# A change to a kernel

A Trainium2 kernel in raw Bass. Each change is traced through the code before it is run; then its result is given, and at the end why.

## The inputs

The reference program's inputs, by name, type and shape:

~~~text
L0_attn_x: float32 [16, 512, 128]
L0_attn_W_in: float32 [128, 512]
L0_attn_W_xp: float32 [256, 129]
L0_attn_W_B: float32 [64, 256]
L0_attn_W_C: float32 [64, 256]
L0_attn_W_out: float32 [256, 128]
L0_attn_D: float32 [256]
L0_attn_A_log: float32 []
L0_ffn_Wg: float32 [8, 128]
L0_ffn_ln_scale: float32 [8, 128]
L0_ffn_ln_bias: float32 [8, 128]
L0_ffn_W1: float32 [8, 128, 32]
L0_ffn_b1: float32 [8, 32]
L0_ffn_W2: float32 [8, 32, 128]
L0_ffn_b2: float32 [8, 128]
L1_attn_Wq: float32 [1024, 128]
L1_attn_Wk: float32 [1024, 128]
L1_attn_Wv: float32 [128, 128]
L1_attn_Wdl: float32 [192, 128]
L1_attn_Wdt: float32 [16, 128]
L1_attn_Wout: float32 [128, 128]
L1_attn_A_log: float32 [16]
L1_attn_dt_bias: float32 [16]
L1_attn_Lp: float32 [16, 12]
L1_attn_ln_g: float32 [128]
L1_attn_ln_b: float32 [128]
L1_ffn_wf: float32 [128, 128]
L1_ffn_uf: float32 [128, 128]
L1_ffn_bf: float32 [128]
L1_ffn_wi: float32 [128, 128]
L1_ffn_ui: float32 [128, 128]
L1_ffn_bi: float32 [128]
L1_ffn_wc: float32 [128, 128]
L1_ffn_uc: float32 [128, 128]
L1_ffn_bc: float32 [128]
L1_ffn_wo: float32 [128, 128]
L1_ffn_uo: float32 [128, 128]
L1_ffn_bo: float32 [128]
L1_ffn_in_c: float32 [128]
~~~

## The kernel

This version passes the check below. Parts that the changes do not touch are left out, as marked.

~~~python
import numpy as np
B, T, D = 16, 512, 128
TILES = T // 128
INNER, STATE = 256, 64
E, HID = 8, 32
H, HS, HD = 16, 64, 8
LEVELS = 10
CHUNK = 32
NODES = 32
EPS = 1e-5
BIG = 1e30
def _weight_columns():
# ... lines 13 to 31 left out
def build(nc, x, weights, consts, out):
# ... lines 33 to 39 left out
    with ExitStack() as ctx:
        def sb(name, cols, dt=fp32, rows=128):
            return ctx.enter_context(nc.sbuf_tensor(name, [rows, cols], dt))
# ... lines 43 to 49 left out
        def w(name, a=0, b=None, rows=128):
            at, width = wat[name]
            t = W if at < kept else gx
            at -= 0 if at < kept else kept
            return t[0:rows, at + a:at + (width if b is None else b)]
        def k(name, a=0, b=None, rows=128):
            at, width = cat[name]
            return K[0:rows, at + a:at + (width if b is None else b)]
# ... lines 58 to 66 left out
        expert_b = sb("expert_b", E * HID, bf16, 32)
# ... lines 68 to 71 left out
        mv0 = sb("mv0", TILES * 2)
        sm0 = sb("sm0", 8 * TILES)
# ... lines 74 to 76 left out
        xhT = sb("xhT", T)
        sp0 = sb("sp0", T)
        decay0 = sb("decay0", T)
# ... lines 80 to 87 left out
        mask_b = sb("mask_b", T, bf16, 32)
        oh_b = sb("oh_b", T, bf16, 32)
# ... lines 90 to 96 stand in the diff
        vdw = sb("vdw", TILES * VDW)
        lam = sb("lam", TILES * 160)
        dts = sb("dts", 10 * 64)
        cgC = sb("cgC", T, fp32, 16)
        cgt = sb("cgt", 64)
# ... lines 102 to 106 left out
        pair = sb("pair", TILES * 512)
        nodesT = sb("nodesT", TILES * 512)
        self_lam = sb("self_lam", TILES * 512)
        vp = sb("vp", 2048)
        nodes = vp
        vbd = sb("vbd", TILES * 512)
        rs = sb("rs", 2048)
        ms = sb("ms", 2048)
        yt, ytT, ob = rs[:, 0:T], rs[:, T:2 * T], rs[:, 2 * T:3 * T]
        tf, ti, tg = nodesT[:, 0:T], nodesT[:, T:2 * T], nodesT[:, 2 * T:3 * T]
        ym = sb("ym", 2 * 512)
        lv = sb("lv", 512)
        lvs = sb("lvs", 128)
        c2 = sb("c2", T)
        hx_dram = nc.dram_tensor("hx_scratch", (B, 128, T), fp32, kind="Internal").ap()
        res_dram = nc.dram_tensor("res_scratch", (B, 128, T), fp32, kind="Internal").ap()
        res = sb("res", T)
        WQ, WK = w("Wq"), w("Wk")
        P0 = [psum(f"p0_{n}") for n in range(3)]
        P1 = [psum(f"p1_{n}") for n in range(5)]
        names = """loaded folded setup_ps setup_ev setup_done
# ... lines 128 to 132 left out
            st1_ready mv1_ready ln1_ready r1_ready xn1_ready x1T_ps x1T_ready vdw_ps vdw_ready hx_stored
            lam_steps lam_ready dt_in dt_act dt_steps g_ready gT_ps cgC_ready cgT_ps cgt_ready cgc_ps
            lev_diff lev_neg e4_ready alpha_steps beta_ready vp_ready r_ps r_copied m_ps m_copied
# ... lines 136 to 142 stand in the diff
            return not (isinstance(i, int) and i == 0 and n == 0)
        def tile(t, n, width=128):
            return t[:, n * width:(n + 1) * width]
        def view(ap, spec, **sizes):
            return ap.rearrange(spec, **sizes)
        def spread(ap, shape):
            return ap.broadcast_to(shape)
# ... lines 150 to 159 left out
        def _(sp):
# ... lines 161 to 179 left out
            def stages(i, j):
                if j is not None:
                    load_x(j)
                if i is not None:
                    store_hx(i)
                    store_res(i)
            def after():
# ... lines 187 to 204 left out
        def _(pe):
            def before():
# ... lines 207 to 228 left out
                for g in range(4):
                    for n, (lhs, rhs) in enumerate(((WQ, WK), (WK, WQ))):
                        bank = (P1[3], P1[4])[n] if g % 2 == 0 else (P0[2], P0[1])[n]
# ... lines 232 to 240 left out
            def turn_x(j):
# ... lines 242 to 247 left out
                if later(j):
                    pe.wait_ge(R["g1_ready"], j)
# ... lines 250 to 253 left out
            def logits(j):
                if later(j):
                    pe.wait_ge(R["x1_ready"], j)
                pe.wait_ge(R["xnT_ready"], j + 1)
                pe.matmul(P0[2][0:32, :], w("WgT"), xnT[:, :], start=True, stop=True).then_inc(R["logit_ps"], 1)
                pe.matmul(P0[0][:, :], Mdelta[:, :], xnT[:, :], start=True, stop=True).then_inc(R["delta_ps"], 1)
# ... lines 260 to 282 stand in the diff
                    pe.wait_ge(R[name], j + 1)
                for n in range(TILES):
                    o, t = tile(P0[2], n), slice(128 * n, 128 * n + 128)
                    pe.matmul(o, y[:, t], w("Wout0", 0, D), start=True, stop=False)
                    pe.matmul(o, y[:, 128 * n + T:128 * n + T + 128], w("Wout0", D), start=False, stop=False)
                    pe.matmul(o, gelu[:, t], w("W2", 0, D), start=False, stop=False)
# ... lines 289 to 315 stand in the diff
                pe.wait_ge(R["gx_copied"], 16 * i + 13)
                pe.wait_ge(R["g_ready"], i + 1)
# ... lines 318 to 321 left out
            def sums_to_tokens(i):
                pe.wait_ge(R["loaded"], 48)
# ... lines 324 to 334 left out
            def left_halves(i):
                pe.wait_ge(R["vp_ready"], i + 1)
                for n in range(TILES):
# ... lines 338 to 341 left out
                    bank = P1[(3 + n) % 5]
# ... lines 343 to 347 left out
                    pe.matmul(bank[:, 0:cols], tile(xn1, n), vp[:, at:at + cols], start=True, stop=True)\
                        .then_inc(R["r_ps"], 1)
            def node_matrices(i):
                pe.wait_ge(R["r_copied"], 4 * i + 4)
                pe.wait_ge(R["lev_diff"], i + 1)
                for g in range(4):
                    bank = P1[(2 + g) % 5]
                    for a in range(4):
                        h = 4 * g + a
                        mm = pe.matmul(bank[:, 120 * a:120 * a + 120], tile(GT, h),
                                       view(rs[:, 0:1920], "p (n c) -> p n c", c=128)[:, :, HD * h:HD * h + HD],
                                       start=True, stop=True)
# ... lines 360 to 366 stand in the diff
                for c in range(4):
                    mm = pe.matmul(P1[1][32 * c:32 * c + 32, :], x1T[:, 128 * n + 32 * c:128 * n + 32 * c + 32],
                                   view(gx[:, :], "p (h t) -> p h t", h=H)[:, :, 128 * n + 32 * c:128 * n + 32 * c + 32],
# ... lines 370 to 375 stand in the diff
                    pe.wait_ge(R["dlam_ready"], 4 * i + n)
                pe.matmul(P1[2][:, :], k("left"), tile(nodesT, n, 512), start=True, stop=False)
# ... lines 378 to 384 stand in the diff
                for c in range(2):
                    pe.matmul(bank[64 * c:64 * c + 64, 0:128], x1T[:, 128 * n + 64 * c:128 * n + 64 * c + 64],
                              node(4 * n + c), start=True, stop=True)
                full = [4 * n + 2] + [[], [3], [7], [11, 7]][n]
                for a, m in enumerate(full):
# ... lines 390 to 397 stand in the diff
                    at = 512 * n + 128 * g
# ... lines 399 to 405 stand in the diff
                    mm = pe.matmul(P1[4][32 * c:32 * c + 32, 0:128], k("sum_heads"),
# ... lines 407 to 458 stand in the diff
                for n in range(TILES):
                    mm = pe.matmul(tile(P1[0], n), tile(c2, n), w("uo"), start=True, stop=True)
                mm.then_inc(R["cp_ps"], 1)
            schedule(pe, stages, before, after)
        @block.scalar
        def _(act):
            def logs():
                act.preload_act_table_set("natural_log_exp_and_others")
            def gelus():
                act.preload_act_table_set("gelu_and_others")
            def before():
# ... lines 470 to 478 left out
                act.activation(Mdelta[:, :], P1[1][:, 0:128], ACT.Copy).then_inc(R["setup_ev"], 1)
                act.wait_ge(R["setup_ps"], 4)
                act.activation(MB[:, :], P1[2][:, 0:256], ACT.Copy).then_inc(R["setup_ev"], 1)
                act.activation(MC[:, :], P1[2][:, 256:512], ACT.Copy).then_inc(R["setup_ev"], 1)
                act.mul(w("uo"), w("uo"), 0.5).then_inc(R["setup_ev"], 1)
                for g in range(4):
                    for n, dst in enumerate((G, GT)):
                        bank = (P1[3], P1[4])[n] if g % 2 == 0 else (P0[2], P0[1])[n]
                        act.wait_ge(R["setup_ps"], 5 + 2 * g + n)
                        act.activation(tile(dst, g, 512), bank[:, :], ACT.Copy, scale=HS ** -0.5)\
                            .then_inc(R["setup_ev"], 1)
                act.wait_ge(R["setup_ev"], 14)
# ... lines 491 to 502 stand in the diff
                if later(j):
                    act.wait_ge(R["z1_ps"], j)
                act.wait_ge(R["xnT_ps"], j + 1)
                act.activation(xnT[:, :], P0[0][:, :], ACT.Copy).then_inc(R["xnT_ready"], 1)
                if later(j):
                    act.wait_ge(R["u1_ps"], j)
                act.wait_ge(R["xhT_ps"], j + 1)
                act.activation(xhT[:, :], P0[1][:, :], ACT.Copy).then_inc(R["xhT_ready"], 1)
            def delta(j):
# ... lines 512 to 521 left out
            def xi_copy(j):
                if later(j):
                    act.wait_ge(R["yd1_ready"], j)
                for q, bank in ((0, 1), (1, 2)):
                    act.wait_ge(R[f"xi{q}_ps"], j + 1)
                    act.activation(tile(xi, q, T), P0[bank][:, :], ACT.Copy).then_inc(R[f"xi{q}_ready"], 1)
            def gates0(j):
                for q, bank in ((0, 1), (1, 2)):
                    if later(j):
                        act.wait_ge(R[f"y{q}_ready"], j)
                    act.wait_ge(R[f"z{q}_ps"], j + 1)
                    act.activation(tile(th, q, T), P0[bank][:, :], ACT.Tanh, scale=0.5).then_inc(R[f"th{q}_ready"], 1)
                if later(j):
                    act.wait_ge(R["out0_ps"], j)
                for q in range(2):
# ... lines 537 to 551 stand in the diff
                if later(i):
                    act.wait_ge(R["vbd_ready"], 4 * i)
                if later(i):
                    act.wait_ge(R["vp_ready"], i)
                if later(i):
# ... lines 557 to 563 stand in the diff
                        if later(i):
                            act.wait_ge(R["s_ps"], 4 * i)
                    act.wait_ge(R["gx_ps"], 16 * i + h + 1)
                    act.activation(tile(gx, h, T), P1[h % 5][:, :], ACT.Copy).then_inc(R["gx_copied"], 1)
            def gate_logs(i):
                act.wait_ge(R["dt_in"], i + 1)
                act.activation(dts[:, 64:128], dts[:, 0:64], ACT.Abs).then_inc(R["dt_act"], 1)
                act.wait_ge(R["dt_act"], 3 * i + 1)
                act.activation(dts[:, 128:192], dts[:, 64:128], ACT.Exp, scale=-1.0).then_inc(R["dt_act"], 1)
                act.wait_ge(R["dt_act"], 3 * i + 2)
                act.activation(dts[:, 192:256], dts[:, 128:192], ACT.Ln, bias=1.0).then_inc(R["dt_act"], 1)
            def lam_logs(i):
# ... lines 576 to 589 left out
            def level_decay(i):
                act.wait_ge(R["lev_neg"], i + 1)
                act.activation(e4[:, :], lev[:, :], ACT.Exp).then_inc(R["e4_ready"], 1)
            def pair_decay(i):
                act.wait_ge(R["diff_min"], i + 1)
                act.activation(pair[:, :], pair[:, :], ACT.Exp).then_inc(R["decay_ready"], 1)
            def left_halves(i):
                if later(i):
                    act.wait_ge(R["m_ps"], 4 * i)
                for n in range(TILES):
                    cols = 384 if n == 3 else 512
                    act.wait_ge(R["r_ps"], 4 * i + n + 1)
                    act.activation(rs[:, 512 * n:512 * n + cols], P1[(3 + n) % 5][:, 0:cols], ACT.Copy)\
                        .then_inc(R["r_copied"], 1)
            def node_matrices(i):
                if later(i):
                    act.wait_ge(R["lev_ps"], 4 * i)
                for g in range(4):
                    act.wait_ge(R["m_ps"], 4 * i + g + 1)
                    src = view(P1[(2 + g) % 5][:, 0:480], "p (a n e) -> p a n e", a=4, e=HD)
                    dst = view(ms[:, 0:1920], "p (n g a e) -> p g a n e", g=4, a=4, e=HD)[:, g]
                    for a in range(4):
                        cp = act.activation(dst[:, a], src[:, a], ACT.Copy)
                    cp.then_inc(R["m_copied"], 1)
            def project_out(i):
                act.wait_ge(R["ytT_ps"], i + 1)
                act.activation(ytT[:, :], P1[1][:, :], ACT.Copy).then_inc(R["ytT_ready"], 1)
            def recurrence(i):
# ... lines 618 to 659 stand in the diff
            def before():
                dve.wait_ge(R["loaded"], 48)
# ... lines 662 to 686 left out
                step(dve.tensor_scalar(w("gates_c"), w("gates_c"), 0.5, None, ALU.mult))
                step(dve.tensor_scalar(w("gate_b", 0, 2), w("gate_b", 0, 2), 0.5, None, ALU.mult))
# ... lines 689 to 693 left out
            def stats(src, st, mv, st_ready, mv_ready, i):
                for n in range(TILES):
                    last = dve.bn_stats(st[:, 6 * n:6 * n + 6], tile(src, n))
                last.then_inc(R[st_ready], 1)
                dve.wait_ge(R["loaded"], 48)
                dve.wait_ge(R[st_ready], i + 1)
                for n in range(TILES):
                    last = dve.bn_aggr(mv[:, 2 * n:2 * n + 2], st[:, 6 * n:6 * n + 6])
                last.then_inc(R[mv_ready], 1)
            def normalise(dst, src, mv, r):
                for n in range(TILES):
                    last = dve.tensor_scalar(tile(dst, n), tile(src, n), mv[:, 2 * n:2 * n + 1], r[:, n:n + 1],
                                             ALU.subtract, ALU.mult)
                return last
            def norm0(j):
# ... lines 709 to 753 left out
            def delta(j):
                dve.wait_ge(R["sp0_steps"], 3 * j + 3)
                if later(j):
                    dve.wait_ge(R["h1_ready"], j)
                dve.scalar_tensor_tensor(decay0[:, :], P0[0][:, :], 0.0, sp0[:, :], ALU.max, ALU.add)\
                    .then_inc(R["delta_ready"], 1)
# ... lines 760 to 781 left out
            def gates0(j):
# ... lines 783 to 791 left out
            def sum0(j):
                dve.wait_ge(R["out0_ps"], j + 1)
                if later(j):
                    dve.wait_ge(R["res_init"], j)
                dve.tensor_tensor(x1[:, :], P0[2][:, :], xin[:, :], ALU.add).then_inc(R["x1_ready"], 1)
            def norm1(i):
                dve.wait_ge(R["x1_ready"], i + 1)
# ... lines 799 to 806 stand in the diff
                c = lambda n: dts[:, 64 * n:64 * n + 64]
                heads = lambda ap: view(ap, "p (k h) -> p k h", k=TILES)
                dve.wait_ge(R["vdw_ready"], 4 * i + 4)
                dve.tensor_tensor(heads(c(0)), view(vdw[:, :], "p (k c) -> p k c", k=TILES)[:, :, 288:304],
                                  spread(w("dtb").unsqueeze(1), [128, TILES, H]), ALU.add).then_inc(R["dt_in"], 1)
                dve.wait_ge(R["dt_act"], 3 * i + 2)
                dve.tensor_scalar(c(4), c(2), 1.0, 1.0, ALU.add, ALU.subtract).then_inc(R["dt_steps"], 1)
                dve.wait_ge(R["dt_act"], 3 * i + 3)
                dve.wait_ge(R["dt_steps"], 6 * i + 1)
                dve.scalar_tensor_tensor(c(5), c(4), 0.0, c(4), ALU.is_equal, ALU.add).then_inc(R["dt_steps"], 1)
# ... lines 817 to 833 left out
            def node_rows(i):
# ... lines 835 to 849 left out
                if later(i):
                    dve.wait_ge(R["c_ready"], i)
                dve.transpose(nodesT[:, :], nodes[:, :]).then_inc(R["nodesT_ready"], 1)
            def sums(i):
                dve.wait_ge(R["gT_ps"], i + 1)
                dve.tensor_tensor_scan(cgC[:, :], ones[:, :], P1[1][0:16, :], 0.0, ALU.mult, ALU.add)\
                    .then_inc(R["cgC_ready"], 1)
                dve.wait_ge(R["cgT_ps"], i + 1)
# ... lines 858 to 868 stand in the diff
                dve.tensor_tensor(view(lev[:, 0:128], "p (a m) -> p a m", a=2), view(P[:, 64:192], "p (a m) -> p a m", a=2),
                                  spread(cgt[:, :].unsqueeze(1), [128, 2, 64]), ALU.subtract)
# ... lines 871 to 873 left out
                dve.tensor_tensor(view(lev[:, 192:256], "p (a h) -> p a h", a=TILES),
                                  spread(P[:, 224:240].unsqueeze(1), [128, TILES, H]),
                                  view(cgt[:, :], "p (a h) -> p a h", a=TILES), ALU.subtract).then_inc(R["lev_diff"], 1)
# ... lines 877 to 888 left out
                e = view(e4[:, :], "p (l k h) -> p k l h", l=4, k=TILES)
                if later(i):
# ... lines 891 to 900 stand in the diff
                dve.tensor_tensor(tile(pair, n, 512), tile(pair, n, 512), P1[2][:, :], ALU.mult)\
                    .then_inc(R["dlam_ready"], 1)
                dve.wait_ge(R["s_ps"], 4 * i + n + 1)
                dve.wait_ge(R["dlam_ready"], 4 * i + n + 1)
                dve.tensor_tensor(tile(pair, n, 512), tile(pair, n, 512), P1[1][:, :], ALU.mult)\
                    .then_inc(R["w_ready"], 1)
            def level_sum(i, n):
                dve.wait_ge(R["lev_ps"], 4 * i + n + 1)
# ... lines 909 to 920 left out
            def own_heads(i, n):
                dve.wait_ge(R["y1_ps"], 4 * i + n + 1)
                if later(i, n // 2):
                    dve.wait_ge(R["y2_ps"], 4 * i + n - 1)
                dve.tensor_tensor(view(tile(ym, n % 2, 512), "p (m a e) -> p m a e", m=16, a=4),
                                  view(P1[3][:, :], "p (m a e) -> p m a e", m=16, a=4),
                                  spread(k("own_head").unsqueeze(1).unsqueeze(3), [128, 16, 4, HD]), ALU.mult)\
                    .then_inc(R["ym_ready"], 1)
            def tile_sum(i, n):
                dve.wait_ge(R["y2_ps"], 4 * i + n + 1)
                dve.wait_ge(R["levsum_ready"], 4 * i + n + 1)
                if n == 0:
                    if later(i):
                        dve.wait_ge(R["ytT_ps"], i)
                dve.tensor_tensor(tile(yt, n), lvs[:, :], P1[4][:, 0:128], ALU.add).then_inc(R["yt_ready"], 1)
            def norm2(i):
# ... lines 937 to 947 stand in the diff
                    dve.wait_ge(R["c_ready"], i)
                dve.scalar_tensor_tensor(tf[:, :], tf[:, :], 1.0, c2[:, :], ALU.add, ALU.mult).then_inc(R["fa_ready"], 1)
                dve.wait_ge(R["tg_ready"], i + 1)
                dve.wait_ge(R["ti_ready"], i + 1)
                dve.scalar_tensor_tensor(ti[:, :], ti[:, :], 1.0, tg[:, :], ALU.add, ALU.mult).then_inc(R["ib_ready"], 1)
                dve.wait_ge(R["fa_ready"], i + 1)
                dve.wait_ge(R["ib_ready"], i + 1)
                dve.wait_ge(R["g_ps"], i + 1)
# ... lines 956 to 986 stand in the diff
                                  spread(w("bo").unsqueeze(1), [128, TILES, D]), ALU.add).then_inc(R["cp_ready"], 1)
                dve.wait_ge(R["cp_ready"], 1)
                def add_tanh(b):
                    dve.wait_ge(R["fin_tanh"], b + 1)
                    t = tile(y, b % 2, T)
                    dve.tensor_tensor(t, t, tile(gelu, b % 2, T), ALU.add).then_inc(R["fin_add"], 1)
                for b in range(B):
                    dve.wait_ge(R[f"fin_loaded{b % 2}"], 32 * (b // 2 + 1))
                    t = tile(gelu, b % 2, T)
                    dve.tensor_tensor(t, t, xi[:, 0:T], ALU.add).then_inc(R["fin_sum"], 1)
                    if b >= 1:
                        add_tanh(b - 1)
                add_tanh(B - 1)
# ... lines 1000 to 1026 stand in the diff
                    bt = view(beta[:, 80 * n:80 * n + 80], "p (s h) -> p s h", h=H)
                    for slot, count in runs:
                        last = pool.tensor_tensor(view(vp[:, at:at + 128 * count], "p (s h e) -> p s h e", s=count, e=HD),
                                                  spread(v.unsqueeze(1), [128, count, H, HD]),
                                                  spread(bt[:, slot:slot + count].unsqueeze(3), [128, count, H, HD]),
# ... lines 1032 to 1050 stand in the diff
    return a.reshape(n, rows, -1).transpose(1, 0, 2).reshape(rows, -1)
def _pack(columns, parts):
# ... lines 1053 to 1141 left out
~~~

## The check

Each version is built for the chip and then run in the instruction-level simulator with its race detector on. The run must end, and the outputs must be finite and agree with the reference within bounds. A version can fail by a data race, a semaphore race, a deadlock, NaN or inf, wrong values, a read of memory that it has not written, or a refusal by the build. The simulator fills memory that was never written with NaN and refuses most reads of bytes that still belong to an earlier tile. The race detector takes semaphore waits and drains, with what follows from them, as order. Queue order serves between TensorE's matmuls and transposes, except in the row-tile case below; on another engine it does not order a compute instruction's write after an earlier compute instruction's read, whatever the distance. It also counts as data races, when nothing orders them, two engines on one PSUM bank and 32-partition quadrant, reads included; two matmuls from different row tiles of one tiling mode into one bank and quadrant; and two Pool instructions in which different Q7 cores both read or both write the same 16 partitions, the cores being counted from each operand's start partition. A wait on an engine's compute instruction covers its earlier compute instructions. Most reads of SBUF or PSUM bytes last written under another tensor's name are refused, padding included.

## Change 1, to the kernel above

~~~diff
--- before.py
+++ after.py
@@ -90,7 +90,11 @@
         x1 = sb("x1", T)
         st1 = sb("st1", TILES * 6)
         mv1 = sb("mv1", TILES * 2)
-        sm1 = sb("sm1", 4 * TILES)
+        sm1 = sb("sm1", 2 * TILES)
+        st2 = sb("st2", TILES * 6)
+        mv2 = sb("mv2", TILES * 2)
+        sm2 = sb("sm2", 2 * TILES)
+        skip = sb("skip", T)
         xn1 = sb("xn1", T)
         x1T = sb("x1T", T)
         VDW = 432
@@ -136,7 +140,7 @@
             gx_ps gx_copied cgrow_ready diff_ready diff_min decay_ready nodes_ready nodesT_ready self_ready
             s_ps lam_ps dlam_ready w_ready vbd_ready y1_ps ym_ready y2_ps lev_ps lev_ready levsum_ready
             yt_ready ytT_ps ytT_ready wo_ps ob_ready st2_ready mv2_ready ln2_ready r2_ready n_ready
-            res_init ng_ready res_ready res_stored f_ps i_ps g_ps tf_ready ti_ready tg_ready fa_ready ib_ready c_ready
+            res_init skip_ready ng_ready res_ready res_stored f_ps i_ps g_ps tf_ready ti_ready tg_ready fa_ready ib_ready c_ready
             cp_ps cp_ready fin_loaded0 fin_loaded1 fin_sum fin_tanh fin_add fin_stored""".split()
         R = {n: sem(n) for n in names}
         def later(i, n=0):
@@ -260,23 +264,34 @@
             def project(j, bank, free, value, lhs, done):
                 pe.wait_ge(R[free], value)
                 pe.matmul(P0[bank][:, :], lhs, xnT[:, :], start=True, stop=True).then_inc(R[done], 1)
-            def scan_in(j):
+            def scan_xb(j):
                 project(j, 1, "xhT_ready", j + 1, w("Win", 0, 128), "xi0_ps")
                 project(j, 2, "top1_steps", 7 * j + 1, w("Win", 128, 256), "xi1_ps")
                 project(j, 0, "delta_ready", j + 1, MB[:, 0:128], "b0_ps")
                 project(j, 1, "xi0_ready", j + 1, MB[:, 128:256], "b1_ps")
+            def scan_c(j):
                 project(j, 2, "xi1_ready", j + 1, MC[:, 0:128], "c0_ps")
                 project(j, 0, "bx0_ready", j + 1, MC[:, 128:256], "c1_ps")
-            def gate_in(j):
-                project(j, 1, "bx1_ready", j + 1, w("Win", 256, 384), "z0_ps")
-                project(j, 2, "ch0_ready", j + 1, w("Win", 384, 512), "z1_ps")
+            def gate_z(j):
+                if later(j):
+                    project(j, 1, "tf_ready", j, w("Win", 256, 384), "z0_ps")
+                    project(j, 2, "ti_ready", j, w("Win", 384, 512), "z1_ps")
+                else:
+                    project(j, 1, "bx1_ready", 1, w("Win", 256, 384), "z0_ps")
+                    project(j, 2, "ch0_ready", 1, w("Win", 384, 512), "z1_ps")
+            def gate_u(j):
                 pe.wait_ge(R["top1_steps"], 7 * j + 7)
-                for q, bank, free, done in ((0, 0, "ch1_ready", "u0_ps"), (1, 1, "sz0_ready", "u1_ps")):
-                    pe.wait_ge(R[free], j + 1)
-                    pe.matmul(P0[bank][:, :], expert_b[0:8, 128 * q:128 * q + 128], mask_b[0:8, :],
+                for q in range(2):
+                    if q == 1:
+                        pe.wait_ge(R["sz0_ready"], j + 1)
+                    elif later(j):
+                        pe.wait_ge(R["tg_ready"], j)
+                    else:
+                        pe.wait_ge(R["ch1_ready"], 1)
+                    pe.matmul(P0[q][:, :], expert_b[0:8, 128 * q:128 * q + 128], mask_b[0:8, :],
                               start=True, stop=False)
-                    pe.matmul(P0[bank][:, :], w("W1", 128 * q, 128 * q + 128), xhT[:, :],
-                              start=False, stop=True).then_inc(R[done], 1)
+                    pe.matmul(P0[q][:, :], w("W1", 128 * q, 128 * q + 128), xhT[:, :],
+                              start=False, stop=True).then_inc(R[f"u{q}_ps"], 1)
             def out0(j):
                 pe.wait_ge(R["sz1_ready"], j + 1)
                 for name in ("y0_ready", "y1_ready", "g0_ready", "g1_ready"):
@@ -289,27 +304,28 @@
                     pe.matmul(o, gelu[:, 128 * n + T:128 * n + T + 128], w("W2", D), start=False, stop=False)
                     mm = pe.matmul(o, oh_b[0:24, t], b2_b[0:24, :], start=False, stop=True)
                 mm.then_inc(R["out0_ps"], 1)
-            def turn_x1(i):
-                if later(i):
-                    pe.wait_ge(R["lev_ready"], 4 * i)
-                pe.wait_ge(R["xn1_ready"], i + 1)
+            def turn_x1(j):
+                if later(j):
+                    pe.wait_ge(R["lev_ready"], 4 * j)
+                pe.wait_ge(R["xn1_ready"], j + 1)
                 for n in range(TILES):
                     mm = pe.transpose(tile(P1[0], n), tile(xn1, n), ident)
                 mm.then_inc(R["x1T_ps"], 1)
-            def values(i):
-                pe.wait_ge(R["x1T_ready"], i + 1)
-                for n, free in enumerate(("ob_ready", "tf_ready", "ti_ready", "tg_ready")):
-                    if later(i):
-                        pe.wait_ge(R[free], i)
-                    pe.matmul(P1[1 + n][:, 0:VDW], tile(x1T, n), w("Wvdw"), start=True, stop=True)\
+            def values(j):
+                pe.wait_ge(R["x1T_ready"], j + 1)
+                for n, free in enumerate(("dlam_ready", "ym_ready", "yt_ready", "x1T_ready")):
+                    if n < 3 and later(j):
+                        pe.wait_ge(R[free], 4 * j)
+                    pe.matmul(P1[(2 + n) % 5][:, 0:VDW], tile(x1T, n), w("Wvdw"), start=True, stop=True)\
                         .then_inc(R["vdw_ps"], 1)
             def heads(i, a, b):
                 for h in range(a, b):
                     if h == 0:
-                        pe.wait_ge(R["x1T_ready"], i + 1)
-                    elif h < 5:
-                        pe.wait_ge(R["vdw_ready"], 4 * i + h)
-                    else:
+                        pe.wait_ge(R["vdw_ready"], 4 * i + 4)
+                    elif h == 1:
+                        if later(i):
+                            pe.wait_ge(R["ob_ready"], i)
+                    elif h >= 5:
                         pe.wait_ge(R["gx_copied"], 16 * i + h - 4)
                     pe.matmul(P1[h % 5][:, :], tile(G, h), x1T[:, :], start=True, stop=True).then_inc(R["gx_ps"], 1)
             def gates_to_rows(i):
@@ -360,7 +376,7 @@
                     mm.then_inc(R["m_ps"], 1)
             def pairs(i, n):
                 if n == 0:
-                    pe.wait_ge(R["m_copied"], 4 * i + 4)
+                    pe.wait_ge(R["r_copied"], 4 * i + 4)
                     pe.wait_ge(R["gx_copied"], 16 * i + 16)
                 else:
                     pe.wait_ge(R["w_ready"], 4 * i + n)
@@ -370,6 +386,7 @@
                                    start=True, stop=True)
                 mm.then_inc(R["s_ps"], 1)
                 if n == 0:
+                    pe.wait_ge(R["m_copied"], 4 * i + 1)
                     pe.wait_ge(R["nodesT_ready"], i + 1)
                     pe.wait_ge(R["self_ready"], i + 1)
                 else:
@@ -378,7 +395,7 @@
                 pe.matmul(P1[2][:, :], ident, tile(self_lam, n, 512), start=False, stop=True).then_inc(R["lam_ps"], 1)
             def levels(i, n):
                 pe.wait_ge(R["m_copied"], 4 * i + 4)
-                if later(i, n):
+                if n > 0:
                     pe.wait_ge(R["lev_ready"], 4 * i + n)
                 node = lambda a: tile(ms, a)
                 bank = P1[0]
@@ -390,8 +407,9 @@
                     mm = pe.matmul(bank[:, 128 * (a + 1):128 * (a + 2)], tile(x1T, n), node(m), start=True, stop=True)
                 mm.then_inc(R["lev_ps"], 1)
             def chunk_values(i, n):
-                if later(i, n):
+                if n > 0:
                     pe.wait_ge(R["ym_ready"], 4 * i + n)
+                pe.wait_ge(R["m_copied"], 4 * i + 4)
                 pe.wait_ge(R["w_ready"], 4 * i + n + 1)
                 pe.wait_ge(R["vbd_ready"], 4 * i + n + 1)
                 for g in range(4):
@@ -399,7 +417,7 @@
                     mm = pe.matmul(tile(P1[3], g), pair[:, at:at + 128], vbd[:, at:at + 128], start=True, stop=True)
                 mm.then_inc(R["y1_ps"], 1)
             def chunk_sums(i, n):
-                if later(i, n):
+                if n > 0:
                     pe.wait_ge(R["yt_ready"], 4 * i + n)
                 pe.wait_ge(R["ym_ready"], 4 * i + n + 1)
                 for c in range(4):
@@ -407,52 +425,82 @@
                                    view(tile(ym, n % 2, 512), "p (g c v) -> p g c v", g=4, c=4)[:, :, c, :],
                                    start=True, stop=True)
                 mm.then_inc(R["y2_ps"], 1)
-            def project_out(i):
+            def turn_out(i):
                 pe.wait_ge(R["w_ready"], 4 * i + 4)
                 pe.wait_ge(R["yt_ready"], 4 * i + 4)
                 for n in range(TILES):
                     mm = pe.transpose(tile(P1[1], n), tile(yt, n), ident)
                 mm.then_inc(R["ytT_ps"], 1)
+            def project_out(i):
                 pe.wait_ge(R["ytT_ready"], i + 1)
                 for n in range(TILES):
                     mm = pe.matmul(tile(P1[1], n), tile(ytT, n), w("WoutT"), start=True, stop=True)
                 mm.then_inc(R["wo_ps"], 1)
-            def recurrence(i):
+            def recurrence(i, j):
                 if later(i):
                     pe.wait_ge(R["c_ready"], i)
-                for n, (free, value, done) in enumerate((("dlam_ready", 4 * i + 4, "f_ps"), ("ym_ready", 4 * i + 4, "i_ps"),
-                                                         ("yt_ready", 4 * i + 4, "g_ps"))):
-                    pe.wait_ge(R[free], value)
-                    pe.matmul(P1[2 + n][:, :], w("gates_x", 128 * n, 128 * n + 128), x1T[:, :], start=True, stop=False)
-                    pe.matmul(P1[2 + n][:, :], w("gates_c", 128 * n, 128 * n + 128), c2[:, :],
+                for n, (bank, free, done) in enumerate(((1, "bx1_ready", "f_ps"), (2, "ch0_ready", "i_ps"),
+                                                        (0, "ch1_ready", "g_ps"))):
+                    if j is not None:
+                        pe.wait_ge(R[free], j + 1)
+                    else:
+                        pe.wait_ge(R[("g1_ready", "x1_ready", "g0_ready")[n]], B)
+                    pe.matmul(P0[bank][:, :], w("gates_x", 128 * n, 128 * n + 128), x1T[:, :], start=True, stop=False)
+                    pe.matmul(P0[bank][:, :], w("gates_c", 128 * n, 128 * n + 128), c2[:, :],
                               start=False, stop=True).then_inc(R[done], 1)
             def stages(i, j):
                 if i is not None:
-                    turn_x1(i)
-                    values(i)
                     heads(i, 0, 8)
                 if j is not None:
                     turn_x(j)
+                if i is not None:
+                    heads(i, 8, H)
+                if j is not None:
                     logits(j)
                 if i is not None:
-                    heads(i, 8, H)
                     gates_to_rows(i)
+                if j is not None:
+                    scan_xb(j)
+                if i is not None:
                     sums_to_tokens(i)
                 if j is not None:
-                    scan_in(j)
+                    scan_c(j)
                 if i is not None:
                     left_halves(i)
                     node_matrices(i)
-                    for n in range(TILES):
-                        pairs(i, n)
-                        levels(i, n)
-                        chunk_values(i, n)
-                        chunk_sums(i, n)
+                    pairs(i, 0)
+                    levels(i, 0)
+                    recurrence(i, j)
+                    chunk_values(i, 0)
+                    pairs(i, 1)
+                    chunk_sums(i, 0)
+                    levels(i, 1)
+                if j is not None:
+                    gate_z(j)
+                if i is not None:
+                    chunk_values(i, 1)
+                    pairs(i, 2)
+                    chunk_sums(i, 1)
+                    levels(i, 2)
+                if j is not None:
+                    gate_u(j)
+                if i is not None:
+                    chunk_values(i, 2)
+                    pairs(i, 3)
+                    chunk_sums(i, 2)
+                    levels(i, 3)
+                if j is not None:
+                    out0(j)
+                if i is not None:
+                    chunk_values(i, 3)
+                    chunk_sums(i, 3)
+                    turn_out(i)
+                if j is not None:
+                    turn_x1(j)
+                if i is not None:
                     project_out(i)
-                    recurrence(i)
-                if j is not None:
-                    gate_in(j)
-                    out0(j)
+                if j is not None:
+                    values(j)
             def after():
                 pe.wait_ge(R["c_ready"], B)
                 pe.wait_ge(R["lev_ready"], 4 * B)
@@ -491,12 +539,12 @@
                 act.mul(neg_a0[:, :], neg_a0[:, :], -1.0).then_inc(R["setup_done"], 1)
             def rstd0(j):
                 act.wait_ge(R["mv0_ready"], j + 1)
-                act.activation(sm0[:, 0:4], view(mv0[:, :], "p (k s) -> p k s", s=2)[:, :, 1], ACT.Ln, bias=EPS_COL)\
+                act.activation(sm0[:, 0:4], view(mv0[:, :], "p (k s) -> p k s", s=2)[:, :, 1], ACT.Ln, bias=EPS)\
                     .then_inc(R["ln0_steps"], 1)
                 act.wait_ge(R["ln0_steps"], 2 * j + 1)
                 act.activation(sm0[:, 4:8], sm0[:, 0:4], ACT.Exp, scale=-0.5).then_inc(R["r0_ready"], 1)
                 act.wait_ge(R["vr_steps"], 2 * j + 2)
-                act.activation(sm0[:, 16:20], sm0[:, 12:16], ACT.Ln, bias=EPS_COL).then_inc(R["ln0_steps"], 1)
+                act.activation(sm0[:, 16:20], sm0[:, 12:16], ACT.Ln, bias=EPS).then_inc(R["ln0_steps"], 1)
                 act.wait_ge(R["ln0_steps"], 2 * j + 2)
                 act.activation(sm0[:, 20:24], sm0[:, 16:20], ACT.Exp, scale=-0.5).then_inc(R["q0_ready"], 1)
             def turned(j):
@@ -537,15 +585,16 @@
                     act.wait_ge(R[f"u{q}_ps"], j + 1)
                     act.activation(tile(gelu, q, T), P0[q][:, :], ACT.Gelu, bias=bias_u[:, q:q + 1])\
                         .then_inc(R[f"g{q}_ready"], 1)
-            def rstd(i, mv, ready, ln, done):
+            def rstd(i, mv, sm, ready, ln, done):
                 act.wait_ge(R[ready], i + 1)
-                act.activation(sm1[:, 0:4], view(mv, "p (k s) -> p k s", s=2)[:, :, 1], ACT.Ln, bias=EPS_COL)\
+                act.activation(sm[:, 0:4], view(mv, "p (k s) -> p k s", s=2)[:, :, 1], ACT.Ln, bias=EPS)\
                     .then_inc(R[ln], 1)
                 act.wait_ge(R[ln], i + 1)
-                act.activation(sm1[:, 4:8], sm1[:, 0:4], ACT.Exp, scale=-0.5).then_inc(R[done], 1)
+                act.activation(sm[:, 4:8], sm[:, 0:4], ACT.Exp, scale=-0.5).then_inc(R[done], 1)
             def turned1(i):
                 if later(i):
                     act.wait_ge(R["g_ps"], i)
+                    act.wait_ge(R["lev_ps"], 4 * i)
                 act.wait_ge(R["x1T_ps"], i + 1)
                 act.activation(x1T[:, :], P1[0][:, :], ACT.Copy).then_inc(R["x1T_ready"], 1)
             def values(i):
@@ -557,7 +606,8 @@
                     act.wait_ge(R["hx_stored"], 16 * i)
                 for n in range(TILES):
                     act.wait_ge(R["vdw_ps"], 4 * i + n + 1)
-                    act.activation(tile(vdw, n, VDW), P1[1 + n][:, 0:VDW], ACT.Copy).then_inc(R["vdw_ready"], 1)
+                    act.activation(tile(vdw, n, VDW), P1[(2 + n) % 5][:, 0:VDW], ACT.Copy)\
+                        .then_inc(R["vdw_ready"], 1)
             def heads(i, a, b):
                 for h in range(a, b):
                     if h == 0:
@@ -618,42 +668,50 @@
                 for n, (ps, dst, done, scale) in enumerate((("f_ps", tf, "tf_ready", 0.5), ("i_ps", ti, "ti_ready", 0.5),
                                                             ("g_ps", tg, "tg_ready", 1.0))):
                     act.wait_ge(R[ps], i + 1)
-                    act.activation(dst[:, :], P1[2 + n][:, :], ACT.Tanh, bias=w("gate_b", n, n + 1), scale=scale)\
+                    act.activation(dst[:, :], P0[(1 + n) % 3][:, :], ACT.Tanh, bias=w("gate_b", n, n + 1), scale=scale)\
                         .then_inc(R[done], 1)
             def stages(i, j):
+                if i is not None:
+                    gate_logs(i)
+                    heads(i, 0, 4)
+                    lam_logs(i)
+                    heads(i, 4, 8)
+                if j is not None:
+                    rstd0(j)
+                if i is not None:
+                    heads(i, 8, 12)
+                if j is not None:
+                    turned(j)
+                if i is not None:
+                    heads(i, 12, H)
+                if j is not None:
+                    delta(j)
+                    xi_copy(j)
+                if i is not None:
+                    level_decay(i)
+                    left_halves(i)
+                    pair_decay(i)
+                    node_matrices(i)
+                gelus()
+                if i is not None:
+                    recurrence(i)
+                if j is not None:
+                    gates0(j)
                 logs()
-                if i is not None:
-                    rstd(i, mv1[:, :], "mv1_ready", "ln1_ready", "r1_ready")
-                    turned1(i)
-                    values(i)
-                    gate_logs(i)
-                    lam_logs(i)
-                    heads(i, 0, 8)
-                if j is not None:
-                    rstd0(j)
-                    turned(j)
-                    delta(j)
-                if i is not None:
-                    heads(i, 8, H)
-                if j is not None:
-                    xi_copy(j)
-                if i is not None:
-                    level_decay(i)
-                    pair_decay(i)
-                    left_halves(i)
-                    node_matrices(i)
+                if j is not None:
+                    rstd(j, mv1[:, :], sm1, "mv1_ready", "ln1_ready", "r1_ready")
+                if i is not None:
                     project_out(i)
-                    rstd(i, mv1[:, :], "mv2_ready", "ln2_ready", "r2_ready")
+                if j is not None:
+                    turned1(j)
+                    values(j)
+                if i is not None:
+                    rstd(i, mv2[:, :], sm2, "mv2_ready", "ln2_ready", "r2_ready")
+            def after():
                 gelus()
-                if i is not None:
-                    recurrence(i)
-                if j is not None:
-                    gates0(j)
-            def after():
                 for b in range(B):
                     act.wait_ge(R["fin_sum"], b + 1)
                     act.activation(tile(gelu, b % 2, T), tile(gelu, b % 2, T), ACT.Tanh).then_inc(R["fin_tanh"], 1)
-            EPS_COL = EPS
             schedule(act, stages, before, after)
         @block.vector
         def _(dve):
@@ -799,8 +857,7 @@
                 stats(x1, st1, mv1, "st1_ready", "mv1_ready", i)
                 dve.wait_ge(R["r1_ready"], i + 1)
                 if later(i):
-                    dve.wait_ge(R["ob_ready"], i)
-                if later(i):
+                    dve.wait_ge(R["skip_ready"], i)
                     dve.wait_ge(R["r_ps"], 4 * i)
                 normalise(xn1, x1, mv1, sm1[:, 4:8]).then_inc(R["xn1_ready"], 1)
             def gates1(i):
@@ -858,11 +915,6 @@
                 if later(i):
                     dve.wait_ge(R["diff_ready"], i)
                 dve.tensor_copy(cgt[:, :], P1[2][:, 0:64]).then_inc(R["cgt_ready"], 1)
-                dve.wait_ge(R["cgt_ready"], i + 1)
-                if later(i):
-                    dve.wait_ge(R["y1_ps"], 4 * i)
-                dve.transpose(view(pair[:, :], "p (m t) -> p m t", t=CHUNK), spread(cgt[:, :].unsqueeze(2), [128, 64, CHUNK]))\
-                    .then_inc(R["cgrow_ready"], 1)
             def level_factors(i):
                 dve.wait_ge(R["cgc_ps"], i + 1)
                 P = P1[2]
@@ -891,10 +943,19 @@
                     dve.wait_ge(R["vp_ready"], i)
                 dve.tensor_tensor(bt[:, :, 0:2], spread(e[:, :, 0:1], [128, TILES, 2, H]), bm[:, :, 0:2], ALU.mult)
                 dve.tensor_tensor(bt[:, :, 2:5], e[:, :, 1:4], bm[:, :, 2:5], ALU.mult).then_inc(R["beta_ready"], 1)
-            def pair_min(i):
+            def pair_exponents(i):
+                dve.wait_ge(R["cgt_ready"], i + 1)
+                if later(i):
+                    dve.wait_ge(R["y1_ps"], 4 * i)
+                dve.transpose(view(pair[:, :], "p (m t) -> p m t", t=CHUNK), spread(cgt[:, :].unsqueeze(2), [128, 64, CHUNK]))\
+                    .then_inc(R["cgrow_ready"], 1)
+                pw = view(pair[:, :], "p (m t) -> p m t", t=CHUNK)
+                dve.wait_ge(R["cgrow_ready"], i + 1)
+                dve.tensor_tensor(pw, pw, spread(cgt[:, :].unsqueeze(2), [128, 64, CHUNK]), ALU.subtract)\
+                    .then_inc(R["diff_ready"], 1)
                 dve.wait_ge(R["diff_ready"], i + 1)
                 dve.tensor_scalar(pair[:, :], pair[:, :], 0.0, None, ALU.min).then_inc(R["diff_min"], 1)
-            def decay_lam(i, n):
+            def pair_weights(i, n):
                 if n == 0:
                     dve.wait_ge(R["decay_ready"], i + 1)
                 dve.wait_ge(R["lam_ps"], 4 * i + n + 1)
@@ -937,11 +998,11 @@
                 dve.wait_ge(R["wo_ps"], i + 1)
                 if later(i):
                     dve.wait_ge(R["ng_ready"], i)
-                dve.tensor_tensor(ob[:, :], P1[1][:, :], xn1[:, :], ALU.add).then_inc(R["ob_ready"], 1)
+                dve.tensor_tensor(ob[:, :], P1[1][:, :], skip[:, :], ALU.add).then_inc(R["ob_ready"], 1)
                 dve.wait_ge(R["ob_ready"], i + 1)
-                stats(ob, st1, mv1, "st2_ready", "mv2_ready", i)
+                stats(ob, st2, mv2, "st2_ready", "mv2_ready", i)
                 dve.wait_ge(R["r2_ready"], i + 1)
-                normalise(ob, ob, mv1, sm1[:, 4:8]).then_inc(R["n_ready"], 1)
+                normalise(ob, ob, mv2, sm2[:, 4:8]).then_inc(R["n_ready"], 1)
             def recurrence(i):
                 dve.wait_ge(R["tf_ready"], i + 1)
                 if later(i):
@@ -956,31 +1017,49 @@
                 dve.scalar_tensor_tensor(c2[:, :], tf[:, :], 0.5, ti[:, :], ALU.mult, ALU.add).then_inc(R["c_ready"], 1)
             def stages(i, j):
                 if i is not None:
-                    norm1(i)
                     gates1(i)
+                if j is not None:
+                    norm0(j)
+                if i is not None:
                     lam_sum(i)
                     node_rows(i)
                 if j is not None:
-                    norm0(j)
                     top1(j)
                     delta(j)
                 if i is not None:
                     sums(i)
                     level_factors(i)
-                    pair_min(i)
+                    pair_exponents(i)
                 if j is not None:
                     scans(j)
                 if i is not None:
-                    for n in range(TILES):
-                        decay_lam(i, n)
-                        level_sum(i, n)
-                        own_heads(i, n)
-                        tile_sum(i, n)
+                    pair_weights(i, 0)
+                    level_sum(i, 0)
+                    own_heads(i, 0)
+                    pair_weights(i, 1)
+                    tile_sum(i, 0)
+                    recurrence(i)
+                    level_sum(i, 1)
+                    own_heads(i, 1)
+                    pair_weights(i, 2)
+                    tile_sum(i, 1)
+                if j is not None:
+                    gates0(j)
+                if i is not None:
+                    level_sum(i, 2)
+                    own_heads(i, 2)
+                    pair_weights(i, 3)
+                    tile_sum(i, 2)
+                    level_sum(i, 3)
+                if j is not None:
+                    sum0(j)
+                if i is not None:
+                    own_heads(i, 3)
+                    tile_sum(i, 3)
+                if j is not None:
+                    norm1(j)
+                if i is not None:
                     norm2(i)
-                    recurrence(i)
-                if j is not None:
-                    gates0(j)
-                    sum0(j)
             def after():
                 dve.wait_ge(R["cp_ps"], 1)
                 dve.tensor_tensor(view(xi[:, 0:T], "p (k d) -> p k d", d=D), view(P1[0][:, :], "p (k d) -> p k d", d=D),
@@ -1000,27 +1079,32 @@
             schedule(dve, stages, before, after)
         @block.gpsimd
         def _(pool):
-            def stages(i, j):
-                if i is None:
-                    return
-                pool.wait_ge(R["x1_ready"], i + 1)
-                if later(i):
-                    pool.wait_ge(R["res_stored"], 16 * i)
+            def residual(j):
+                pool.wait_ge(R["x1_ready"], j + 1)
+                if later(j):
+                    pool.wait_ge(R["res_stored"], 16 * j)
                 pool.tensor_tensor(view(res[:, :], "p (k d) -> p k d", d=D), view(x1[:, :], "p (k d) -> p k d", d=D),
                                    spread(w("lnbias").unsqueeze(1), [128, TILES, D]), ALU.add).then_inc(R["res_init"], 1)
+            def own_values(i):
+                pool.wait_ge(R["vdw_ready"], 4 * i + 4)
+                if later(i):
+                    pool.wait_ge(R["y1_ps"], 4 * i)
+                for n in range(TILES):
+                    v = view(vdw[:, VDW * n:VDW * n + 128], "p (g v) -> p g v", g=4)
+                    pool.tensor_tensor(view(tile(vbd, n, 512), "p (g c v) -> p g c v", g=4, c=4),
+                                       spread(v.unsqueeze(2), [128, 4, 4, 32]),
+                                       spread(k("own_chunk").unsqueeze(1).unsqueeze(3), [128, 4, 4, 32]), ALU.mult)\
+                        .then_inc(R["vbd_ready"], 1)
+            def own_level(i):
                 pool.wait_ge(R["lam_ready"], i + 1)
                 if later(i):
                     pool.wait_ge(R["lam_ps"], 4 * i)
                 pool.tensor_tensor(view(self_lam[:, :], "p (m t) -> p m t", t=CHUNK),
                                    spread(view(lam[:, :], "p (m l) -> p m l", l=LEVELS)[:, :, 0:1], [128, 64, CHUNK]),
                                    spread(k("diag").unsqueeze(1), [128, 64, CHUNK]), ALU.mult).then_inc(R["self_ready"], 1)
-                pool.wait_ge(R["cgrow_ready"], i + 1)
-                pw = view(pair[:, :], "p (m t) -> p m t", t=CHUNK)
-                pool.tensor_tensor(pw, pw, spread(cgt[:, :].unsqueeze(2), [128, 64, CHUNK]), ALU.subtract)\
-                    .then_inc(R["diff_ready"], 1)
+            def level_values(i):
+                pool.wait_ge(R["nodesT_ready"], i + 1)
                 pool.wait_ge(R["beta_ready"], i + 1)
-                if later(i):
-                    pool.wait_ge(R["r_ps"], 4 * i)
                 at = 0
                 for n, runs in enumerate((((0, 5),), ((0, 3), (4, 1)), ((0, 4),), ((0, 3),))):
                     v = view(vdw[:, VDW * n:VDW * n + 128], "p (h e) -> p h e", e=HD)
@@ -1032,19 +1116,28 @@
                                                   ALU.mult)
                         at += 128 * count
                 last.then_inc(R["vp_ready"], 1)
-                if later(i):
-                    pool.wait_ge(R["y1_ps"], 4 * i)
-                for n in range(TILES):
-                    v = view(vdw[:, VDW * n:VDW * n + 128], "p (g v) -> p g v", g=4)
-                    pool.tensor_tensor(view(tile(vbd, n, 512), "p (g c v) -> p g c v", g=4, c=4),
-                                       spread(v.unsqueeze(2), [128, 4, 4, 32]),
-                                       spread(k("own_chunk").unsqueeze(1).unsqueeze(3), [128, 4, 4, 32]), ALU.mult)\
-                        .then_inc(R["vbd_ready"], 1)
+            def keep_skip(i):
+                pool.wait_ge(R["loaded"], 48)
+                if later(i):
+                    pool.wait_ge(R["ob_ready"], i)
+                pool.tensor_copy(skip[:, :], xn1[:, :]).then_inc(R["skip_ready"], 1)
+            def finish(i):
                 pool.wait_ge(R["n_ready"], i + 1)
                 pool.tensor_tensor(view(ob[:, :], "p (k d) -> p k d", d=D), view(ob[:, :], "p (k d) -> p k d", d=D),
                                    spread(w("lng").unsqueeze(1), [128, TILES, D]), ALU.mult).then_inc(R["ng_ready"], 1)
                 pool.wait_ge(R["ng_ready"], i + 1)
                 pool.tensor_tensor(res[:, :], res[:, :], ob[:, :], ALU.add).then_inc(R["res_ready"], 1)
+            def stages(i, j):
+                if i is None:
+                    residual(j)
+                    return
+                own_values(i)
+                own_level(i)
+                keep_skip(i)
+                level_values(i)
+                finish(i)
+                if j is not None:
+                    residual(j)
             schedule(pool, stages, lambda: None, lambda: None)
 def _columns_of(a, rows=128):
     n = a.shape[0] // rows
~~~

### Trace

1. The hunks in the diff's order.
- Allocations: `sm1` shrinks to 8 columns; `st2`, `mv2`, `sm2`, `skip` are new.
- Semaphore `skip_ready` is added.
- PE stage 0: `scan_in` and `gate_in` split into four parts. `z`/`u` now wait on `tf_ready`, `ti_ready`, `tg_ready`.
- PE `turn_x1`/`values` move to index j; the `vdw` banks become P1[2], P1[3], P1[4], P1[0]. `heads` waits change.
- PE `pairs`, `levels`, `chunk_values`, `chunk_sums`: waits change. `project_out` is split.
- PE `recurrence` moves from P1[2..4] to P0[1], P0[2], P0[0], and in `stages` from after all tiles to between tile 0 and tile 1.
- ACT: `rstd` takes `sm`, `turned1` gains `lev_ps`, banks follow, `recurrence` runs straight after `node_matrices`.
- DVE: the transpose and subtraction of `pair` join in `pair_exponents`; `norm2` uses `skip`, `st2`, `mv2`, `sm2`; the stages interleave.
- Pool: split into functions, with `keep_skip` new.

2. New small buffers. `st2` is written by `bn_stats` and read after `st2_ready`. `mv2` is read by ACT after `mv2_ready`, and `sm2[:, 4:8]` by DVE after `r2_ready`. `sm1` is used only at 0:4 and 4:8, inside 8 columns. First reads follow writes. Growth is 24+8+8+512-8 = 544 fp32 columns, 2176 bytes per partition; the full total cannot be formed.

3. `skip`. Does the Pool copy see `xn1` of trip i? `own_values(i)` waits `vdw_ready` 4i+4, which follows `x1T_ready` i+1, `x1T_ps` i+1 and `xn1_ready` i+1. The next `norm1(1)` waits `skip_ready` 1 and `r_ps` 4 before writing `xn1`. The next copy waits `ob_ready` i. DVE's read in `norm2(i)` follows `wo_ps` i+1, which leads back through `vp_ready` i+1, issued after the copy on Pool. Closed both ways.

4. `x1T`. `turned1(1)` waits `g_ps` 1 and `lev_ps` 4. The pair reads precede `lev_ps` 4 on PE, and the gate reads precede `g_ps` 1. Closed.

5. `rs` and its slices. For i=1, `left_halves(1)` on ACT overwrites `yt`, `ytT`, `ob` of trip 0. It waits `r_ps`, which needs `vp_ready` 2, and Pool issues that after `finish(0)`, whose last op reads `ob`. A wait on an engine's compute instruction covers its earlier compute instructions, so this closes. The PE reads of `ytT` are earlier on PE.

6. P1 banks. Right-half products `r` use 3, 4, 0, 1; `m` uses 2, 3, 4, 0. `pairs(i,0)` writes P1[1] after `r_copied` 4i+4 and P1[2] after `m_copied` 4i+1, the copy of group 0 from P1[2]. `chunk_values` and `levels` wait `m_copied` 4i+4. Tile 3 of `vdw` goes to P1[0] after `x1T_ready`. `heads` 0 waits `vdw_ready` 4i+4. Closed.

7. P0 banks. For (i,j)=(0,1), `f` takes P0[1] after `bx1_ready` 2, `i` takes P0[2] after `ch0_ready` 2, `g` takes P0[0] after `ch1_ready` 2. Then `z0` waits `tf_ready` 1, `z1` waits `ti_ready` 1, `u0` waits `tg_ready` 1. On the last trip `g1_ready`, `x1_ready`, `g0_ready` at 16 free the banks. The counts agree.

8. Does the interleaving deadlock? PE `recurrence(0,1)` needs the scans, which DVE does before `pair_weights(0,0)`. ACT then runs the tanh group without needing tile 1. PE `gate_u` needs `sz0_ready`, issued on DVE after `tile_sum(i,1)`, whose PE producer `chunk_sums(i,1)` precedes `gate_u`. PE `turn_x1(j)` precedes `project_out(i)`, while ACT `rstd(j)` precedes its `project_out(i)`; neither waits on the other's later part. No cycle shows.

9. Destinations of the moved gates: `tf, ti, tg = nodesT[:, 0:T], nodesT[:, T:2 * T], nodesT[:, 2 * T:3 * T]`. With T=512, `tf` is columns 0:512, `ti` 512:1024, `tg` 1024:1536. The line is untouched by the diff. The other reader is `pe.matmul(P1[2][:, :], k("left"), tile(nodesT, n, 512), ...)`: tile 0 reads 0:512, tile 1 512:1024, tile 2 1024:1536, tile 3 1536:2048. Are all those reads done when ACT writes?

10. Order for i=0, j=1. PE issues `pairs(0,0)`, `levels(0,0)`, `recurrence(0,1)`, `chunk_values(0,0)`, `pairs(0,1)`. The `f_ps` wait covers `pairs(0,0)`, so `tf` is safe. ACT waits `i_ps` 1 and writes `ti`, columns 512:1024. `pairs(0,1)` is later on PE than the matmul that raises `i_ps`, so that wait does not cover its read of the same columns.

11. Can another wait order them? `pairs(0,1)` waits `w_ready` 1 and `dlam_ready` 1, both from DVE `pair_weights(0,0)`, which precedes DVE `recurrence(0)`. `chunk_values(0,0)` between them waits `m_copied` 4, `w_ready` 1, `vbd_ready` 1. `m_copied` comes from ACT before its `recurrence`. None depends on `ti_ready`. The ACT side waits only `i_ps` before this write. An ACT write and a PE read of nodesT 512:1024 are unordered.

12. The same for `tg`: ACT writes 1024:1536 after `g_ps` 1, while `pairs(0,2)` reads them after `w_ready` 2, from DVE before its `recurrence`. `gate_z(1)` waits only `tf_ready` and `ti_ready`; `tg_ready` is first waited in `gate_u`, after `pairs(0,2)`. This pair is also open. Middle trips (7,8) repeat both, and so does i=15, with no `gate_z`. Only tile 3's columns lie outside the three slices. In the old order all four `pairs` preceded `recurrence` on PE, so `f_ps` covered every read.

13. Forecast weighing. Banks, `skip`, `x1T` and `rs` close, and no waiting cycle was found. The moved recurrence puts tanh outputs in `nodesT` columns that `pairs(i,1)` and `pairs(i,2)` still have to read. Damaged values would be a consequence, but the accesses lack order on every trip, so the race detector should report a data race on the first full trip.

Verdict before the run: it fails with a data race (chance of passing: 3 in 100).

### Result

The version failed with a data race.

~~~text
RaceCondition: Single-core race (core 0)
READ(nodesT) without proper synchronization with prior op WRITE(nodesT) which is Activation instruction #98, but this READ is only synchronized with Activation instructions through #96.
Prior Instruction I-1339 : ACT Activation wait:S[i_ps]>=1 out=[dt.float32@nodesT_set+512:[[2048, 128], [1, 512]]] in=[dt.float32@p0_2_set:[[512, 128], [1, 512]], dt.float32@W_set+3080:[[3339, 128], [1, 1]], 0.5, 0] func=ActivationFunctionType.Tanh  update:S[ti_ready]++1
Current Instruction I-444 :  PE Matmult wait:S[dlam_ready]>=1 out=[dt.float32@p1_2_set:[[512, 128], [1, 512]]] in=[dt.float32@nodesT_set+512:[[2048, 128], [1, 512]], dt.float32@K_set+512:[[1587, 128], [1, 128]]] start_tensor_calc=True stop_tensor_calc=False tile_size=(128, 128) tile_position=(0, 0) 
~~~

## Trying a fix

Step 11 of the trace found this fault: I-1339 is the ti tanh that waits S[i_ps]>=1 and writes nodesT at +512, and I-444 is the PE left product of pairs(0,1), waiting on dlam_ready and reading the same 512 columns. Step 12's tg case is mended with it.

~~~diff
--- before.py
+++ after.py
@@ -118,5 +118,5 @@
         ms = sb("ms", 2048)
         yt, ytT, ob = rs[:, 0:T], rs[:, T:2 * T], rs[:, 2 * T:3 * T]
-        tf, ti, tg = nodesT[:, 0:T], nodesT[:, T:2 * T], nodesT[:, 2 * T:3 * T]
+        tf, ti, tg = vp[:, 0:T], vp[:, T:2 * T], vp[:, 2 * T:3 * T]
         ym = sb("ym", 2 * 512)
         lv = sb("lv", 512)
@@ -890,4 +890,6 @@
                                          ALU.max, ALU.add).then_inc(R["lam_ready"], 1)
             def node_rows(i):
+                if later(i):
+                    dve.wait_ge(R["c_ready"], i)
                 dve.wait_ge(R["lam_ready"], i + 1)
                 if later(i):
~~~

The last PE reads of vp, in left_halves(i), precede the matmuls that raise f_ps, i_ps and g_ps; pairs(i,0) waited nodesT_ready, so the transpose has read nodes. The new c_ready wait protects the gates from the next node_rows. Space is unchanged, and columns 0:1536 were already overwritten by level_values each trip. The risks are a left-out use of vp before node_rows and a second fault elsewhere in the large reordering. Chance of passing: 77 in 100.

The patched version passed the check.

The run confirms the new home for all three gates; the patched version was not run on a chip. The patch cures the fault and keeps the early recurrence. No run tested the added `c_ready` wait alone. By the printed code it is redundant: `norm2` already has `dve.wait_ge(R["ob_ready"], i + 1)` after `recurrence(i)`, and that wait covers the gate reads before the next `node_rows`. ACT waits on `lam_ps` before the `ti` and `tg` writes would be another place for a repair; no run tried them.

## Why change 1 failed

The rule that decides the case comes from the message and the check text: two engines' accesses to the same bytes, at least one of them a write, must be ordered by waits or drains, or by what follows from them. In the kernel before the change, all four `pairs` preceded `recurrence` on PE, so the `f_ps` wait covered every read.

The Trainium skill's architecture page calls unsynced concurrent access to the same memory a real hazard: a chip could multiply tanh values as node weights (not run).

The trace in hindsight. The forecast was right. Steps 9 to 12 decided it; the message does not report the `tg` case, and the repair clears both. Step 1 puts the moved PE `recurrence` between tile 0 and tile 1; it stands inside tile 0's work, before `chunk_values(i, 0)`, as step 10 lists it. Step 6 only misnames the products `r`, which the code computes in `left_halves`, as right-half products; the banks it gives for them are right. Recounted: 24+8+8+512-8 = 544 columns, 2176 bytes. The result settles that the race is met in the first trip with i=0. The bank, `skip`, `x1T` and `rs` closings agree with the patched version, whose run shows no race there. Step 8's search for a cycle is supported by that run, though DVE's `gates0` body is left out.

To carry over. When a stage is moved earlier among stages of the same trip, list the buffers its outputs alias and check that the wait before each write covers every read the old order placed ahead of it.
